# A change to a kernel

A Trainium2 kernel in raw Bass. Each change is traced through the code before it is run; then its result is given, and at the end why.

## The kernel

This version passes the check below. Parts that the changes do not touch are left out, as marked.

~~~python
from contextlib import ExitStack, contextmanager
import numpy as np
import concourse.bass as bass
from concourse import mybir
ALU = mybir.AluOpType
ACT = mybir.ActivationFunctionType
F32 = mybir.dt.float32
F32R = mybir.dt.float32r
AX_X = mybir.AxisListType.X
P = 128
B, T, D = 8, 256, 256
TOK = B * T
NT = TOK // P
KB = D // P
S = T // P
NH, DH = 16, 16
# ... lines 17 to 19 left out
def f32(ap):
    return ap.bitcast(F32)
def at_least(eng, semaphore, value):
    if not (isinstance(value, int) and value <= 0):
        eng.wait_ge(semaphore, value)
def upto(value, most):
    return min(value, most) if isinstance(value, int) else value
def split_product(pe, out, lhs, rhs, k_blocks):
    steps = [(a, c, k) for k in range(k_blocks) for a, c in ((0, 0), (0, 1), (1, 0))]
    for n, (a, c, k) in enumerate(steps):
        last = pe.matmul(out, lhs(a, k), rhs(c, k), start=(n == 0), stop=(n == len(steps) - 1))
# ... lines 31 to 33 left out
def shared_memory(nc, ctx):
# ... lines 35 to 37 left out
    m.ident = sb("ident", [P, P])
# ... lines 39 to 51 left out
    m.banks = ctx.enter_context(nc.psum_tensor("banks", [P, 8, 512], F32))
    return m
def attention_phase(nc, m, A, ctx, k, first_inputs):
# ... lines 55 to 60 left out
    sem = lambda name: nc.alloc_semaphore(f"a_{name}")
# ... lines 62 to 84 left out
    (x_rest, wt_here, g_here, w_here, id_zero, id_ready, half_ready, upper_ready, iota_done,
# ... lines 86 to 88 left out
     eps_done, rstd_done, row_done, mean_done, w_ready) = (
        sem(n) for n in
# ... lines 91 to 95 left out
    x_first = [sem(f"x{b}_here") for b in range(2)]
    first_here = sem("first_here")
# ... lines 98 to 185 left out
        last = NQ * B - 1
# ... lines 187 to 201 left out
    class Work:
        def __init__(self, maxima):
            self.maxima = maxima
        def level(self, b): pass
# ... lines 206 to 231 left out
        def add(self, b, s): pass
# ... lines 233 to 235 left out
    def _(sp):
# ... lines 237 to 254 left out
        for hb, part in enumerate(w2_lo):
            sp.dma_start(f32(part[:]), e_first("w2T", hb)).then_inc(first_here, 16)
        sp.wait_ge(first_here, 16 * (3 + KB + len(w2_lo)))
    @block.tensor
    def _(pe):
        class PE(Work):
# ... lines 261 to 283 left out
            def spread(self, b, half):
                pe.wait_ge(rr_ready, reached(b, half))
# ... lines 286 to 367 left out
    def _(act):
        class Act(Work):
            def copy_x(self, b):
                act.wait_ge(xt_in, b + 1)
                at_least(act, wt_in, b)
                act.activation(xt[:].rearrange("p k t -> p (k t)"), early, ACT.Copy).then_inc(xt_ready, 1)
            def copy_w(self, b):
# ... lines 375 to 378 left out
                act.activation(wt_x[:, b % 2].rearrange("p k t -> p (k t)"), early, ACT.Copy).then_inc(wt_ready, 1)
            def make_q(self, b, half):
# ... lines 381 to 384 left out
                act.wait_ge(u_ready, reached(b, half))
# ... lines 386 to 411 left out
            def turn_e(self, n):
                if self.maxima:
                    act.wait_ge(turned_in, n + 1)
                    at_least(act, av_done, n)
                    act.activation(turned[:], scores.rearrange("p i s t -> p (i s) t"), ACT.Copy).then_inc(turned_ready, 1)
            def take_out(self, n):
                act.wait_ge(av_done, n + 1)
                at_least(act, yraw_in, n - 1)
                act.activation(outt[:, n % 2, :], av(n), ACT.Copy).then_inc(outt_ready, 1)
            def copy_y(self, b):
                act.wait_ge(yt_in, b + 1)
                at_least(act, proj_in, b)
                act.activation(yt[:].rearrange("p k t -> p (k t)"), own, ACT.Copy).then_inc(yt_ready, 1)
# ... lines 425 to 427 left out
    def _(dve):
        class Dve(Work):
# ... lines 430 to 432 left out
            def level(self, b):
                if b < 2:
                    dve.wait_ge(x_first[b], 16)
                elif b == 2:
                    dve.wait_ge(x_rest, 16)
                self.aggregate(b)
# ... lines 439 to 453 left out
            def columns(self):
# ... lines 455 to 462 left out
                dve.tensor_tensor(gq_of[:, 0:1], gq_col[:], gq_of[:, 1:2], ALU.subtract).then_inc(col_ready, 1)
# ... lines 464 to 469 left out
            def then(self, ins):
                self.steps += 1
                ins.then_inc(prep, 1)
                dve.wait_ge(prep, self.steps)
# ... lines 474 to 477 left out
            def scale_u(self, b, half):
                dve.wait_ge(rr_in, reached(b, half))
# ... lines 480 to 534 left out
            def add(self, b, half):
                if half is None:
                    dve.wait_ge(proj_in, S * b + S)
                    two = m.x_res[:, S * b:S * b + S, :]
                    dve.tensor_tensor(two, two, own.rearrange("p (s c) -> p s c", s=S), ALU.add).then_inc(x1_done, 1)
                else:
                    dve.wait_ge(proj_in, S * b + S)
                    one = m.x_res[:, S * b + half, :]
                    dve.tensor_tensor(one, one, own[:, half * D:(half + 1) * D], ALU.add).then_inc(x1_done, 1)
# ... lines 544 to 564 left out
    def _(pool):
        class Pool(Work):
# ... lines 567 to 585 left out
            def root(self, b):
                pool.wait_ge(ms_ready, b + 1)
                for half in halves(b):
                    part = lambda tile: tile if half is None else tile.rearrange("p (s k h) -> p k s h", s=S, k=KB)[:, half]
                    pool.tensor_tensor(part(rr[:]), part(ms_eps[:]), part(m.neg_half[:, 0:S * NH]), ALU.pow).then_inc(rr_found, 1)
                    pool.wait_ge(rr_found, reached(b, half))
# ... lines 592 to 609 left out
        pool.memset(m.ident[:], 0.0).then_inc(id_zero, 1)
        pool.memset(m.neg_half[:], -0.5).then_inc(half_ready, 1)
        pool.wait_ge(id_zero, 1)
        pool.affine_select(out=m.ident[:], in_=m.ident[:], compare_op=ALU.not_equal, fill=1.0, base=0,
                           pattern=[[-1, P]], channel_multiplier=1).then_inc(id_ready, 1)
        pool.memset(m.ones[:], 1.0).then_inc(upper_ready, 1)
        pool.wait_ge(upper_ready, 1)
        pool.affine_select(out=m.upper[:], in_=m.ones[:], compare_op=ALU.is_ge, fill=0.0, base=-1,
                           pattern=[[1, P]], channel_multiplier=-1).then_inc(upper_ready, 1)
        pool.iota(ints["count_up"][:], [[1, P]], base=0, channel_multiplier=0).then_inc(iota_done, 1)
        pool.iota(ints["group_starts"][:], [[P, NT]], base=0, channel_multiplier=0).then_inc(iota_done, 1)
        pool.iota(ints["token"][:], [[0, 2], [P, NT]], base=-TOK, channel_multiplier=1).then_inc(iota_done, 1)
        pool.iota(ints["neg_row"][:], [[0, 1]], base=0, channel_multiplier=-1).then_inc(iota_done, 1)
        pool.iota(ints["f0"][:], [[1, 4]], base=-4, channel_multiplier=0).then_inc(iota_done, 1)
        pool.iota(ints["f1"][:], [[1, 8]], base=-8, channel_multiplier=0).then_inc(iota_done, 1)
        pool.iota(row_i[:], [[0, 1]], base=0, channel_multiplier=1).then_inc(row_done, 1)
        pool.memset(sixteenth[:], 1.0 / DH).then_inc(row_done, 1)
        pool.wait_ge(row_done, 2)
        pool.affine_select(out=sixteenth[:], in_=sixteenth[:], compare_op=ALU.is_ge, fill=0.0, base=0,
                           pattern=[[-DH, 8]], channel_multiplier=1).then_inc(mean_done, 1)
        pool.wait_ge(mean_done, 1)
        pool.affine_select(out=mean_of[:], in_=sixteenth[:], compare_op=ALU.is_ge, fill=0.0, base=DH - 1,
                           pattern=[[DH, 8]], channel_multiplier=-1).then_inc(mean_done, 1)
# ... lines 633 to 637 left out
        self.gated = gated
# ... lines 639 to 660 left out
def weight_units(v, k):
    AT_ONCE = 1024
    parts = []
    for his, los in zip(*k.weights):
        for hi, lo in zip(his, los):
            step = AT_ONCE // hi.shape[2]
            for e in range(0, v.experts, step):
                parts.append((hi[:, e:e + step, :], lo[:, e:e + step, :]))
    k.up_parts, k.all_parts = KB * v.experts * 2 * v.hidden // AT_ONCE, len(parts)
    def take_low(dve, n):
        hi, lo = parts[n]
        dve.wait_ge(k.hi_done, n + 1)
        dve.tensor_tensor(lo, f32(lo), f32(hi), ALU.subtract).then_inc(k.lo_done, 1)
    k.take_low = take_low
    return parts, take_low
class Ranking:
    def __init__(self, nc, m, v, k, ctx):
        E, NTL = v.experts, v.tiles
        I32, F16 = mybir.dt.int32, mybir.dt.float16
        sb = lambda name, shape, dt=F32: ctx.enter_context(nc.sbuf_tensor(f"{v.tag}k_{name}", shape, dt))
        sem = lambda name: nc.alloc_semaphore(f"{v.tag}k_{name}")
        self.m, self.v, self.k = m, v, k
        self.mx, self.oh, self.eq, self.imin = sb("mx", [P, 2, NT]), sb("oh", [P, 2, E, NT]), sb("eq", [P, E, NT]), sb("imin", [P, NT])
        self.lg2, self.both, self.ex = (sb(n, [P, E, NT]) for n in ("lg2", "both", "ex"))
        self.diff, self.ex2, self.total = (sb(n, [P, NT]) for n in ("diff", "ex2", "total"))
        self.count_of, self.before, self.upto_here, self.full, self.rank, self.picked = (
            sb(n, [P, E, NT]) for n in ("count", "before", "upto_here", "full", "rank", "picked"))
        self.zeros = sb("zeros", [P, E * NT])
        self.ne, self.group_end, self.base, self.groups_of = (sb(n, [P, E]) for n in ("ne", "group_end", "base", "groups_of"))
# ... lines 690 to 697 left out
        (self.step, self.exponentials_done, self.picks, self.ranked, self.rows_ready, self.counted, self.named, self.planed,
         self.zeros_ready, self.tiles_known, self.first_plane, self.numbered) = (
            sem(n) for n in "step exponentials_done picks ranked rows_ready counted named planed "
            "zeros_ready tiles_known first_plane numbered".split())
        self.upto_psum, self.count_psum = m.banks[:, 0, 0:E * NT], m.banks[:, 1, 0:E * NT]
        self.named_psum, self.plane_psum = m.banks[:, 2, 0:NTL], m.banks[:, 0, 0:NTL]
    def clear(self, pool):
        pool.memset(self.zeros[:], 0.0).then_inc(self.zeros_ready, 1)
    def lay_out(self, act):
        act.activation(self.token[:], self.m.token[:], ACT.Copy).then_inc(self.numbered, 1)
        act.activation(self.numbers[:], self.m.count_up[:].unsqueeze(2).broadcast_to([P, P, 2 * NT]),
                       ACT.Copy).then_inc(self.numbered, 1)
# ... lines 710 to 713 left out
    def negate(self, act):
        act.wait_ge(self.tiles_known, 1)
        act.activation(self.tile_plane[:], self.tile_oh[:, :, 0:NT], ACT.Copy, scale=-1.0).then_inc(self.first_plane, 1)
    def count(self, pe):
        flat = self.both[:].rearrange("p e t -> p (e t)")
        pe.wait_ge(self.ranked, 1)
        pe.matmul(self.upto_psum, self.m.upper[:], flat, start=True, stop=True)
        pe.matmul(self.count_psum, self.m.ones[:], flat, start=True, stop=True).then_inc(self.counted, 1)
    def list(self, pe):
        pe.wait_ge(self.rows_ready, 1)
        for j in range(2 * NT):
            last = pe.matmul(self.named_psum, self.row_oh[:, :, j], self.tile_tok[:, :, j],
                             start=(j == 0), stop=(j == 2 * NT - 1))
        last.then_inc(self.named, 1)
        pe.wait_ge(self.first_plane, 1)
        for j in range(NT):
            last = pe.matmul(self.plane_psum, self.row_oh[:, :, j], self.tile_plane[:, :, j],
                             start=(j == 0), stop=(j == NT - 1))
        last.then_inc(self.planed, 1)
    def Steps(self, dve):
        return RankSteps(self, dve)
class RankSteps:
    def __init__(self, rank, dve):
        self.k, self.m, self.v, self.t, self.dve, self.done = rank.k, rank.m, rank.v, rank, dve, 0
        E = rank.v.experts
# ... lines 739 to 741 left out
        self.flat = lambda t: t[:].rearrange("p e t -> p (e t)")
# ... lines 743 to 746 left out
    def choose(self, c):
# ... lines 748 to 754 left out
        if c == 0:
            then(dve.scalar_tensor_tensor(out=self.flat(t.lg2), in0=t.oh[:, 0].rearrange("p e t -> p (e t)"), scalar=-3e38,
                                          in1=self.flat(self.k.logits), op0=ALU.mult, op1=ALU.add))
    def pair(self):
        t, dve = self.t, self.dve
        dve.tensor_tensor(t.both[:], t.oh[:, 0], t.oh[:, 1], ALU.add).then_inc(t.ranked, 1)
        dve.tensor_tensor(t.diff[:], t.mx[:, 1, :], t.mx[:, 0, :], ALU.subtract)
        dve.tensor_tensor(t.eq[:], self.k.logits[:], self.over_e(t.mx[:, 0, :]), ALU.subtract).then_inc(t.picks, 1)
    def place(self):
        t, dve, then, over_e, over_t, flat = self.t, self.dve, self.then, self.over_e, self.over_t, self.flat
        dve.wait_ge(t.counted, 1)
        dve.wait_ge(t.zeros_ready, 1)
        then(dve.tensor_copy(flat(t.count_of), t.count_psum))
        then(dve.tensor_tensor_scan(flat(t.upto_here), flat(t.count_of), t.zeros[:], 0.0, ALU.add, ALU.add))
        then(dve.tensor_tensor(t.before[:], t.upto_here[:], t.count_of[:], ALU.subtract))
        then(dve.tensor_tensor(t.ne[:], t.upto_here[:, :, NT - 1], t.before[:, :, 0], ALU.subtract))
        then(dve.tensor_tensor(t.full[:], over_t(t.ne[:]), over_e(self.m.group_starts[:]), ALU.is_gt))
        then(dve.tensor_reduce(t.groups_of[:], t.full[:], AX_X, ALU.add))
        then(dve.tensor_tensor_scan(t.group_end[:], t.groups_of[:], t.zeros[:, 0:self.v.experts], 0.0, ALU.add, ALU.add))
        then(dve.tensor_tensor(t.base[:], t.group_end[:], t.groups_of[:], ALU.subtract))
        then(dve.scalar_tensor_tensor(out=t.base[:], in0=t.base[:], scalar=float(P), in1=t.before[:, :, 0],
                                      op0=ALU.mult, op1=ALU.subtract))
    def positions(self):
        t, dve, then, flat = self.t, self.dve, self.then, self.flat
        then(dve.tensor_tensor(flat(t.rank), t.upto_psum, flat(t.before), ALU.add))
        then(dve.tensor_tensor(t.rank[:], t.rank[:], self.over_t(t.base[:]), ALU.add))
        for c in range(2):
            then(dve.tensor_tensor(t.picked[:], t.rank[:], t.oh[:, c], ALU.mult))
# ... lines 783 to 806 left out
    def rows(self):
# ... lines 808 to 813 left out
        then(dve.scalar_tensor_tensor(out=t.unused[:], in0=t.plane_psum, scalar=float(TOK), in1=t.unused[:],
                                      op0=ALU.mult, op1=ALU.subtract))
# ... lines 816 to 818 left out
    def weigh(self):
        t, dve, then, weight = self.t, self.dve, self.then, self.k.weight
        dve.wait_ge(t.exponentials_done, 2)
        if self.v.gated == "all":
# ... lines 823 to 827 left out
def first_front(nc, m, v, k, ctx, block):
    E, HS = v.experts, k.shared_hidden
    HSB = HS // P
    sb = lambda name, shape, dt=F32: ctx.enter_context(nc.sbuf_tensor(f"{v.tag}r_{name}", shape, dt))
    sem = lambda name: nc.alloc_semaphore(f"{v.tag}r_{name}")
    th, s1, h = (sb(n, [P, 2, HSB * S * P]) for n in ("th", "s1", "h"))
    xt = sb("xt", [P, B, KB, S * P])
    xn, spare = sb("xn", [P, NT, D]), sb("spare", [1, D])
    (xn_ready, xt_in, xt_ready, logits_in, logits_ready, spare_zero, up_done, th_done, s1_done, h_done, down_done, added) = (
        sem(n) for n in "xn_ready xt_in xt_ready logits_in logits_ready spare_zero up_done th_done s1_done h_done "
        "down_done added".split())
    k.stored, k.hi_done, k.lo_done = (sem(n) for n in "stored hi_done lo_done".split())
# ... lines 840 to 846 stand in the diff
    result = m.banks[:, 7, :]
    @block.sync
    def _(sp):
        sp.wait_ge(spare_zero, 1)
        sp.dma_start(k.xn_dram[TOK:TOK + 1], spare[:]).then_inc(k.stored, 16)
        for b in range(B):
# ... lines 853 to 856 left out
    def _(pool):
        pool.memset(spare[:], 0.0).then_inc(spare_zero, 1)
        rank.clear(pool)
    @block.tensor
    def _(pe):
        def turn(b):
            pe.wait_ge(xn_ready, b + 1)
            at_least(pe, xt_ready, b - 1)
            for kb in range(KB):
                for s in range(S):
                    last = pe.transpose(m.banks[:, b % 2, (kb * S + s) * P:(kb * S + s + 1) * P],
                                        xn[:, S * b + s, kb * P:(kb + 1) * P], m.ident[:])
            last.then_inc(xt_in, 1)
        def gates(b):
            pe.wait_ge(xt_ready, b + 1)
            for s in range(S):
                at = (S * b + s) * E
                for kb in range(KB):
                    last = pe.matmul(m.banks[:, 2, at:at + E], xt[:, b, kb, s * P:(s + 1) * P], k.gate[:, kb, :],
                                     start=(kb == 0), stop=(kb == KB - 1))
            last.then_inc(logits_in, 1)
        def up(c):
            at_least(pe, h_done, c - 1)
            for j, bank in enumerate((glu(c), lin(c))):
                for hb in range(HSB):
                    col = j * HS + hb * P
                    for kb in range(KB):
                        last = pe.matmul(bank[:, hb * S * P:(hb + 1) * S * P], k.s13[:, kb, col:col + P], xt[:, c, kb, :],
                                         start=(kb == 0), stop=(kb == KB - 1))
            last.then_inc(up_done, 1)
        def down(c):
            pe.wait_ge(h_done, c + 1)
            at_least(pe, added, c)
            for s in range(S):
                for hb in range(HSB):
                    last = pe.matmul(result[:, s * D:(s + 1) * D], h[:, c % 2, hb * S * P + s * P:hb * S * P + (s + 1) * P],
                                     k.s2[:, hb, :], start=(hb == 0), stop=(hb == HSB - 1))
            last.then_inc(down_done, 1)
        turn(0)
# ... lines 896 to 916 stand in the diff
    def _(act):
        def take_x(b):
            act.wait_ge(xt_in, b + 1)
            act.activation(xt[:, b].rearrange("p k t -> p (k t)"), m.banks[:, b % 2, :], ACT.Copy).then_inc(xt_ready, 1)
        def take_high(n):
            hi, lo = parts[n]
            act.activation(hi, f32(lo), ACT.Copy).then_inc(k.hi_done, 1)
        def tanh(c):
            act.wait_ge(up_done, c + 1)
            at_least(act, s1_done, c - 1)
            act.activation(th[:, c % 2], glu(c), ACT.Tanh, scale=v.slope / 2).then_inc(th_done, 1)
        act.preload_act_table(ACT.Exp)
        take_x(0)
# ... lines 930 to 947 stand in the diff
        for c in range(5, B):
            tanh(c)
    @block.vector
    def _(dve):
        def norm(b):
            for t in range(S * b, S * b + S):
                last = dve.tensor_scalar(xn[:, t, :], m.x_res[:, t, :], m.mv[:, t, 0:1], m.rstd[:, t:t + 1],
                                         ALU.subtract, ALU.mult)
            last.then_inc(xn_ready, 1)
        def gated(c):
            dve.wait_ge(th_done, c + 1)
            dve.scalar_tensor_tensor(out=s1[:, c % 2], in0=th[:, c % 2], scalar=1.0, in1=glu(c), op0=ALU.add,
                                     op1=ALU.mult).then_inc(s1_done, 1)
            dve.wait_ge(s1_done, c + 1)
            at_least(dve, down_done, c - 1)
            dve.scalar_tensor_tensor(out=h[:, c % 2], in0=s1[:, c % 2], scalar=0.5, in1=lin(c), op0=ALU.mult,
                                     op1=ALU.mult).then_inc(h_done, 1)
        def add(c):
            two = m.x_res[:, S * c:S * c + S, :]
            dve.wait_ge(down_done, c + 1)
# ... lines 968 to 992 stand in the diff
        steps.tables()
        gated(5)
# ... lines 995 to 1005 stand in the diff
def second_front(nc, m, v, k, ctx, block):
    E = v.experts
    sem = lambda name: nc.alloc_semaphore(f"{v.tag}r_{name}")
    logits_ready = sem("logits_ready")
# ... lines 1010 to 1045 stand in the diff
                          k.gate_b[:].unsqueeze(2).broadcast_to([P, E, NT]), ALU.add).then_inc(logits_ready, 1)
        dve.wait_ge(logits_ready, 1)
        steps = rank.Steps(dve)
        steps.choose(0)
        steps.choose(1)
        steps.pair()
        steps.place()
        steps.positions()
        steps.tables()
        steps.experts()
        for n in range(AT_ROWS):
            take_low(dve, n)
        steps.rows()
        for n in range(AT_ROWS, k.up_parts):
            take_low(dve, n)
        steps.weigh()
def expert_phase(nc, m, v, k, ctx, block, A, r):
    HB, NTL, HID = v.hb, v.tiles, v.hidden
    GB, YB, SCATTER_LAG = 6, 8, 3
    sb = lambda name, shape, dt=F32: ctx.enter_context(nc.sbuf_tensor(f"{v.tag}x_{name}", shape, dt))
    sem = lambda name: nc.alloc_semaphore(f"{v.tag}x_{name}")
# ... lines 1067 to 1073 left out
    (xt_in_psum, xth, xtl, up_done, hb1_done, th_done, s1_done, h_done, ht_in_psum, hth, htl, down_done, y_done) = (
        sem(n) for n in
        "xt_in_psum xth xtl up_done hb1_done th_done s1_done h_done ht_in_psum hth htl down_done y_done".split())
    up_read = hb1_done if v.lin_bias else h_done
    gathered = [sem(f"gathered{z}") for z in range(GB)]
    scattered = [sem(f"scattered{z}") for z in range(YB)]
    r_loaded, decay_grown, sign_done, r_edges = (sem(n) for n in "r_loaded decay_grown sign_done r_edges".split())
    PREPARE_FROM = 4
    U = 2 * HID // 512
    up_banks = lambda t: m.banks[:, U * (t % 2):U * (t % 2) + U, :].rearrange("p b n -> p (b n)")
    glu = lambda t: up_banks(t)[:, 0:HID]
    lin = lambda t: up_banks(t)[:, HID:2 * HID]
    x_turned = lambda t: m.banks[:, 4 + t % 2, 0:D]
    h_turned = m.banks[:, 6, 0:HID]
    y_banks = (7, 3) if U == 1 else (7,)
    y_psum = lambda t: m.banks[:, y_banks[t % len(y_banks)], 0:D]
    def schedule(w):
# ... lines 1091 to 1093 left out
        w.up(0)
        w.pick(1)
        w.turn_x(2)
        for t in range(NTL):
            if t + 1 < NTL:
                w.up(t + 1)
# ... lines 1100 to 1104 left out
            if t > 0:
                w.down(t - 1)
        w.down(NTL - 1)
    @block.gpsimd
    def _(pool):
# ... lines 1110 to 1118 left out
        for t in range(NTL + SCATTER_LAG):
# ... lines 1120 to 1126 left out
            if r and t == SCATTER_LAG:
# ... lines 1128 to 1130 left out
                pool.tensor_tensor(r.cen_same[:], m.ident[:], r.mean_of[:], ALU.subtract)
        for z in range(YB):
            pool.wait_ge(scattered[z], 16 * ((NTL - z + YB - 1) // YB))
    if r:
        @block.sync
        def _(sp):
            column = lambda name: A[name].rearrange("(k p) -> p k", p=P)
            sp.wait_ge(y_done, 1)
            for i, n in enumerate("kvr"):
# ... lines 1140 to 1142 left out
            for i, n in enumerate("kvro"):
# ... lines 1144 to 1146 left out
    def _(pe):
        class PE:
            expert = {}
            def turn_x(self, t):
                pe.wait_ge(gathered[t % GB], 16 * (t // GB + 1))
                at_least(pe, xtl, t - 1)
                for kb in range(KB):
                    last = pe.transpose(x_turned(t)[:, kb * P:(kb + 1) * P], xg[:, t % GB, kb * P:(kb + 1) * P], m.ident[:])
# ... lines 1155 to 1157 left out
            def up(self, t):
                e = bass.ds(self.expert[t], 1)
                pe.wait_ge(xth, t + 1)
                pe.wait_ge(xtl, t + 1)
                at_least(pe, up_read, t - 1)
                if t == 0:
                    pe.wait_ge(k.hi_done, k.up_parts)
                    pe.wait_ge(k.lo_done, k.up_parts)
                xt = (xt_hi, xt_lo)
                for u in range(U):
                    out, cols = up_banks(t)[:, u * 512:(u + 1) * 512], slice(u * 512, (u + 1) * 512)
                    steps = [(kb, c, a) for kb in range(KB) for c in range(2) for a in range(2 - c)]
                    for i, (kb, c, a) in enumerate(steps):
                        last = pe.matmul(out, xt[a][:, t % 2, kb * P:(kb + 1) * P], k.weights[c][0][kb][:, e, cols],
# ... lines 1172 to 1177 stand in the diff
                    last = pe.transpose(h_turned[:, hb * P:(hb + 1) * P], h[:, t % 2, hb * P:(hb + 1) * P], m.ident[:])
                last.then_inc(ht_in_psum, 1)
            def down(self, t):
                e = bass.ds(self.expert.pop(t), 1)
# ... lines 1182 to 1190 stand in the diff
                steps = [(hb, c, a) for hb in range(HB) for c in range(2) for a in range(2 - c)]
                for i, (hb, c, a) in enumerate(steps):
                    last = pe.matmul(y_psum(t), ht[a][:, t % 2, hb * P:(hb + 1) * P], k.weights[c][1][hb][:, e, :],
                                     start=(i == 0 and not v.lin_bias), stop=(i == len(steps) - 1))
                last.then_inc(down_done, 1)
        pe.wait_ge(*k.experts_known)
        schedule(PE())
    @block.scalar
    def _(act):
        class Act:
            def pick(self, t): pass
            def turn_x(self, t):
                act.wait_ge(xt_in_psum, t + 1)
                at_least(act, up_done, t - 1)
                act.activation(xt_hi[:, t % 2, :], x_turned(t), ACT.Copy).then_inc(xth, 1)
            def tanh(self, t):
                at_least(act, s1_done, t - 1)
                if v.lin_bias:
                    act.wait_ge(hb1_done, t + 1)
                    act.activation(th[:, t % 2, :], hb1[:, t % 2, 0:HID], ACT.Tanh, scale=v.slope / 2).then_inc(th_done, 1)
                else:
                    act.wait_ge(up_done, t + 1)
                    act.activation(th[:, t % 2, :], glu(t), ACT.Tanh, scale=v.slope / 2).then_inc(th_done, 1)
            def up(self, t):
                if t == 0 or not v.lin_bias:
                    self.tanh(t)
            def turn_h(self, t):
                act.wait_ge(ht_in_psum, t + 1)
                at_least(act, down_done, t - 1)
                act.activation(ht_hi[:, t % 2, :], h_turned, ACT.Copy, scale=0.5).then_inc(hth, 1)
                if v.lin_bias and t + 1 < NTL:
                    self.tanh(t + 1)
            def down(self, t):
                act.wait_ge(down_done, t + 1)
                at_least(act, scattered[t % YB], 16 * (t // YB))
                act.activation(yout[:, t % YB, :], y_psum(t), ACT.Copy).then_inc(y_done, 1)
                if r and t == PREPARE_FROM - 1:
                    act.wait_ge(r_loaded, 16 * 11)
                    act.activation(r.grown[:], r.decay[:], ACT.Exp).then_inc(decay_grown, 1)
        schedule(Act())
    @block.vector
    def _(dve):
        class Dve:
            expert = {}
            def pick(self, t):
                if v.lin_bias:
                    self.expert[t] = dve.value_load(k.expert_of[0:1, t:t + 1], min_val=0, max_val=v.experts - 1)
            def turn_x(self, t):
# ... lines 1239 to 1246 stand in the diff
                at_least(dve, h_done, t - 1)
                dve.scalar_tensor_tensor(out=s1[:, t % 2, :], in0=th[:, t % 2, :], scalar=1.0, in1=glu_part, op0=ALU.add,
                                         op1=ALU.mult).then_inc(s1_done, 1)
                dve.wait_ge(s1_done, t + 1)
                at_least(dve, ht_in_psum, t - 1)
                dve.scalar_tensor_tensor(out=h[:, t % 2, :], in0=lin_part, scalar=float(v.lin_bias), in1=s1[:, t % 2, :],
                                         op0=ALU.add, op1=ALU.mult).then_inc(h_done, 1)
            def up(self, t):
                if v.lin_bias:
                    e = bass.ds(self.expert.pop(t), 1)
                    dve.wait_ge(up_done, t + 1)
                    at_least(dve, h_done, t - 1)
                    dve.tensor_tensor(hb1[:, t % 2, :], up_banks(t), k.b1[:, e, :].rearrange("p e n -> p (e n)"),
                                      ALU.add).then_inc(hb1_done, 1)
                    if t == 0:
                        self.gated(t)
                else:
                    self.gated(t)
            def turn_h(self, t):
                dve.wait_ge(hth, t + 1)
                at_least(dve, down_done, t - 1)
                dve.scalar_tensor_tensor(out=ht_lo[:, t % 2, :], in0=h_turned, scalar=0.5, in1=f32(ht_hi[:, t % 2, :]),
                                         op0=ALU.mult, op1=ALU.subtract).then_inc(htl, 1)
                if v.lin_bias and t + 1 < NTL:
                    self.gated(t + 1)
            def down(self, t):
                if r:
                    self.prepare(t - PREPARE_FROM)
            def prepare(self, n):
# ... lines 1276 to 1282 left out
                elif 1 <= n <= 3 * KB:
# ... lines 1284 to 1289 left out
                elif 3 * KB < n <= 4 * KB:
# ... lines 1291 to 1295 left out
def planes_phase(nc, m, v, k, out, ctx, block):
    sb = lambda name, shape, dt=F32: ctx.enter_context(nc.sbuf_tensor(f"{v.tag}c_{name}", shape, dt))
    sem = lambda name: nc.alloc_semaphore(f"{v.tag}c_{name}")
    y = sb("y", [P, 2, NT, D])
    here = [[sem(f"here{c}{b}") for b in range(B)] for c in range(2)]
    first_added, added, stored = (sem(n) for n in "first_added added stored".split())
    rows = lambda dram, b: dram[S * P * b:S * P * (b + 1)].rearrange("(s p) d -> p s d", p=P)
    def all_scattered(eng):
        for semaphore, value in zip(k.scattered, k.scatters):
            eng.wait_ge(semaphore, value)
# ... lines 1306 to 1331 left out
def rwkv_memory(nc, ctx):
    EB = KB
    r = Names()
    sb = lambda name, shape, dt=F32: ctx.enter_context(nc.sbuf_tensor("r_" + name, shape, dt))
# ... lines 1336 to 1342 left out
def rwkv_phase(nc, m, r, k, ctx, block, A, v, later):
# ... lines 1344 to 1346 left out
    sb = lambda name, shape, dt=F32: ctx.enter_context(nc.sbuf_tensor("r_" + name, shape, dt))
    sem = lambda name: nc.alloc_semaphore("r_" + name)
    y = sb("y", [P, 2, YB * S, D])
    y_at = lambda b: slice(b % YB * S, b % YB * S + S)
# ... lines 1351 to 1368 left out
    done = {n: sem(n) for n in names.split()}
    here = [[sem(f"here{c}{b}") for b in range(B)] for c in range(2)]
    later_here, bias_here, bias_zero, bias_high, bias_low = (
        sem(n) for n in "later_here bias_here bias_zero bias_high bias_low".split())
    flat = lambda t: t.rearrange("p e t -> p (e t)")
    top, k_in = kt[:, 1], kt[:, 0, :, 0:T]
    bank = lambda n: m.banks[:, n, :]
    late_bank = lambda c: bank(2 * (c % 2))
    def schedule(w):
        def front(b):
            w.turn(b)
            w.take_x(b)
# ... lines 1381 to 1396 left out
        for b in range(B):
# ... lines 1398 to 1409 left out
            w.clamp(b)
            if b > 0:
                w.add_shift(b - 1)
                w.project(b - 1)
                w.deviate(b - 1)
            if b > 0 and b + 2 < B:
# ... lines 1416 to 1423 stand in the diff
                w.weigh(b + 3)
# ... lines 1425 to 1430 stand in the diff
            if b + 3 < B:
                w.gather_up(b + 3)
            if b > 0:
                w.add(b - 1)
            if B - 3 <= b < B - 1:
                w.late_norm(2 * (b - B + 3))
# ... lines 1437 to 1444 left out
        w.level(B - 2)
# ... lines 1446 to 1454 left out
        w.level(B - 1)
# ... lines 1456 to 1458 left out
    class Work:
# ... lines 1460 to 1464 left out
        def turn(self, b): pass
        def take_x(self, b): pass
# ... lines 1467 to 1482 left out
        def add(self, b): pass
        def level(self, b): pass
# ... lines 1485 to 1488 left out
    def _(sp):
        for semaphore, value in zip(k.scattered, k.scatters):
            sp.wait_ge(semaphore, value)
# ... lines 1492 to 1495 left out
        for b in range(B):
# ... lines 1497 to 1504 left out
            elif b == YB:
                sp.dma_start(later.b1[:], wide("b1", P)).then_inc(later_here, 16)
            elif b == YB + 1:
                for hb in range(v.hb):
                    sp.dma_start(f32(w2_lo[hb][:]), e_first("w2T", hb)).then_inc(later_here, 16)
            elif b > YB + 1:
# ... lines 1511 to 1521 left out
    def _(pe):
        class PE(Work):
            def turn(self, b):
                pe.wait_ge(done["xn_ready"], b + 1)
                at_least(pe, done["xt_ready"], b)
                for kb in range(KB):
                    for s in range(S):
                        last = pe.transpose(bank(0)[:, (kb * S + s) * P:(kb * S + s + 1) * P],
                                            xn[:, s, kb * P:(kb + 1) * P], m.ident[:])
                last.then_inc(done["xt_in_psum"], 1)
# ... lines 1532 to 1575 left out
            def late_turn(self, c):
# ... lines 1577 to 1581 left out
                for kb in range(KB):
                    for s in range(S):
                        last = pe.transpose(late_bank(c)[:, (kb * S + s) * P:(kb * S + s + 1) * P],
                                            late_x(c)[:, s, kb * P:(kb + 1) * P], m.ident[:])
# ... lines 1586 to 1600 left out
    def _(act):
        class Act(Work):
# ... lines 1603 to 1616 left out
            def take_x(self, b):
                act.wait_ge(done["xt_in_psum"], b + 1)
                at_least(act, done["v_done"], b - 1)
                act.activation(xt[:, b % 2, :, 1:T + 1], bank(0).rearrange("p (k t) -> p k t", k=KB),
                               ACT.Copy).then_inc(done["xt_ready"], 1)
            def products(self, b):
                act.wait_ge(done["r_done"], b + 1)
                at_least(act, done["s1_done"], b)
                act.activation(flat(th[:]), bank(3), ACT.Tanh, scale=0.5).then_inc(done["th_done"], 1)
# ... lines 1626 to 1628 left out
                act.activation(flat(s1[:, b % 2]), flat(th[:]), ACT.Copy, bias=1.0).then_inc(done["s1_done"], 1)
                act.wait_ge(done["k_done"], b + 1)
                at_least(act, done["less_done"], b)
                act.activation(k_in, bank(1).rearrange("p (e t) -> p e t", e=EB), ACT.Copy).then_inc(done["k_ready"], 1)
# ... lines 1633 to 1638 left out
                act.activation(flat(vs[:]), bank(2), ACT.Copy).then_inc(done["v_ready"], 1)
            def square(self, b):
                act.wait_ge(done["centred"], b + 1)
                at_least(act, done["var_done"], b)
                act.activation(flat(sq[:]), bank(4), ACT.Square).then_inc(done["sq_done"], 1)
# ... lines 1644 to 1664 left out
            def late_turn(self, c):
                act.wait_ge(done["late_in"], c + 1)
                at_least(act, done["late_logits"], c - 1)
                act.activation(xt[:, c % 2, :, 1:T + 1], late_bank(c).rearrange("p (k t) -> p k t", k=KB),
                               ACT.Copy).then_inc(done["late_xt"], 1)
# ... lines 1670 to 1672 left out
    def _(dve):
        class Dve(Work):
# ... lines 1675 to 1710 left out
            def falls(self, b):
                dve.wait_ge(done["top_done"], b + 1)
                at_least(dve, done["sc_done"], b)
                dve.tensor_tensor(less[:], kt[:, :, :, 0:T], kt[:, 1:2, :, 1:T + 1].broadcast_to([P, 2, EB, T]),
                                  ALU.subtract).then_inc(done["less_done"], 1)
            def gap(self, b):
                dve.wait_ge(done["ku_ready"], b + 1)
                at_least(dve, done["rel_done"], b)
                dve.tensor_tensor(dif[:], ku[:], top[:, :, 0:T], ALU.subtract).then_inc(done["dif_done"], 1)
# ... lines 1720 to 1739 left out
            def gate(self, b):
# ... lines 1741 to 1744 left out
                dve.tensor_tensor(flat(rw[:]), bank(4), flat(s1[:, b % 2]), ALU.mult).then_inc(done["rw_done"], 1)
# ... lines 1746 to 1753 left out
            def add(self, b):
                dve.wait_ge(done["out_done"], b + 1)
                dve.wait_ge(done["rstd_done"], b + 1)
                dve.wait_ge(done["shift_added"], b + 1)
                for s in range(S):
                    x_t = m.x_res[:, S * b + s, :]
                    last = dve.scalar_tensor_tensor(out=x_t, in0=bank(6)[:, s * D:(s + 1) * D], scalar=rstd[:, s:s + 1],
                                                    in1=x_t, op0=ALU.mult, op1=ALU.add)
                last.then_inc(done["x_done"], 1)
                dve.wait_ge(done["x_done"], b + 1)
                for t in range(S * b, S * b + S):
                    last = dve.bn_stats(m.bn6[:, t, :], m.x_res[:, t, :])
                last.then_inc(done["bn_done"], 1)
            def level(self, b):
                two = slice(S * b, S * b + S)
                dve.wait_ge(done["bn_done"], b + 1)
                for t in range(S * b, S * b + S):
                    last = dve.bn_aggr(m.mv[:, t, :], m.bn6[:, t, :])
                last.then_inc(done["aggr_done"], 1)
                dve.wait_ge(done["aggr_done"], b + 1)
                dve.tensor_scalar(less_mean[:, two], m.mv[:, two, 0], -1.0, None, ALU.mult)
                dve.tensor_scalar(m.var_eps[:, two], m.mv[:, two, 1], LN_EPS, None, ALU.add).then_inc(done["eps_done"], 1)
        schedule(Dve())
    @block.gpsimd
    def _(pool):
        class Pool(Work):
# ... lines 1780 to 1809 left out
            def level(self, b):
                two = slice(S * b, S * b + S)
                pool.wait_ge(done["eps_done"], b + 1)
                pool.tensor_tensor(m.rstd[:, two], m.var_eps[:, two], m.neg_half[:, 0:S], ALU.pow).then_inc(done["next_rstd"], 1)
                pool.wait_ge(done["next_rstd"], b + 1)
                pool.tensor_tensor(neg_mean[:, two], less_mean[:, two], m.rstd[:, two], ALU.mult).then_inc(done["next_mean"], 1)
# ... lines 1816 to 1836 left out
    before = nc.snapshot_sems()
# ... lines 1838 to 1904 left out
~~~

## The check

Each version is built for the chip and then run in the instruction-level simulator with its race detector on. The run must end, and the outputs must be finite and agree with the reference within bounds. A version can fail by a data race, a semaphore race, a deadlock, NaN or inf, wrong values, a read of memory that it has not written, or a refusal by the build. The simulator fills memory that was never written with NaN and refuses most reads of bytes that still belong to an earlier tile.

## Change 1, to the kernel above

~~~diff
--- before.py
+++ after.py
@@ -840,7 +840,6 @@
     k.all_stored = 16 * (B + 1)
     rank = Ranking(nc, m, v, k, ctx)
     parts, take_low = weight_units(v, k)
-    k.later_parts = ()
     k.all_known = ((k.hi_done, k.all_parts), (k.lo_done, k.all_parts))
     glu = lambda c: m.banks[:, 3 + 2 * (c % 2), :]
     lin = lambda c: m.banks[:, 4 + 2 * (c % 2), :]
@@ -896,21 +895,20 @@
         turn(1)
         gates(0)
         up(0)
-        for b in range(2, B):
-            turn(b)
-            gates(b - 1)
-        gates(B - 1)
-        up(1)
-        down(0)
-        up(2)
-        down(1)
-        rank.count(pe)
-        for c in range(2, 5):
+        for c in range(3):
+            for b in (2 * c + 2, 2 * c + 3):
+                turn(b)
+                gates(b - 1)
             up(c + 1)
+            if c == 2:
+                gates(B - 1)
             down(c)
-        rank.list(pe)
-        for c in range(5, B - 1):
+        for c in range(3, B - 1):
             up(c + 1)
+            if c == 3:
+                rank.count(pe)
+            elif c == 5:
+                rank.list(pe)
             down(c)
         down(B - 1)
     @block.scalar
@@ -930,18 +928,26 @@
         take_high(0)
         take_x(1)
         take_high(1)
-        take_high(2)
         tanh(0)
-        for b in range(2, B):
-            take_x(b)
-            take_high(b + 1)
+        for n in (2, 3):
+            take_x(n)
+            take_high(n)
+        take_high(4)
         tanh(1)
+        take_high(5)
+        take_x(4)
+        take_high(6)
+        take_x(5)
+        take_high(7)
+        take_high(8)
+        tanh(2)
+        take_high(9)
+        take_x(6)
+        take_high(10)
+        take_x(7)
         rank.lay_out(act)
-        tanh(2)
+        tanh(3)
         rank.exponentials(act)
-        take_high(9)
-        tanh(3)
-        take_high(10)
         take_high(11)
         tanh(4)
         rank.negate(act)
@@ -968,25 +974,28 @@
             dve.tensor_tensor(two, two, result.rearrange("p (s c) -> p s c", s=S), ALU.add).then_inc(added, 1)
         for b in range(B):
             norm(b)
-        for n in range(3):
+        take_low(dve, 0)
+        gated(0)
+        for n in range(1, 5):
             take_low(dve, n)
-        gated(0)
-        for n in range(3, 8):
+        gated(1)
+        add(0)
+        for n in range(5, 8):
+            take_low(dve, n)
+        gated(2)
+        add(1)
+        for n in range(8, 10):
             take_low(dve, n)
         dve.wait_ge(logits_in, B)
         dve.tensor_copy(k.logits[:], m.banks[:, 2, 0:NT * E].rearrange("p (t e) -> p e t", e=E)).then_inc(logits_ready, 1)
         dve.wait_ge(logits_ready, 1)
         steps = rank.Steps(dve)
         steps.choose(0)
-        gated(1)
-        add(0)
         steps.choose(1)
         steps.pair()
-        gated(2)
-        add(1)
-        steps.place()
         gated(3)
         add(2)
+        steps.place()
         steps.positions()
         gated(4)
         add(3)
@@ -995,11 +1004,11 @@
         add(4)
         steps.experts()
         steps.rows()
+        take_low(dve, 10)
         gated(6)
         add(5)
         steps.weigh()
-        for n in range(8, 12):
-            take_low(dve, n)
+        take_low(dve, 11)
         gated(7)
         add(6)
         add(7)
@@ -1010,36 +1019,67 @@
     k.stored, k.hi_done, k.lo_done = None, sem("hi_done"), sem("lo_done")
     rank = Ranking(nc, m, v, k, ctx)
     parts, take_low = weight_units(v, k)
-    AT_ROWS = 2
-    k.later_parts = ()
+    AT_ROWS, BEFORE_LIST = 2, 2
     down_parts = parts[k.up_parts:]
-    down_high, down_low = sem("down_high"), sem("down_low")
+    down_high, down_left, down_low, neg_zero, neg_ready = (
+        sem(n) for n in "down_high down_left down_low neg_zero neg_ready".split())
     k.all_known = ((down_high, len(down_parts)), (down_low, len(down_parts)))
+    neg_ident = ctx.enter_context(nc.sbuf_tensor(f"{v.tag}r_neg_ident", [P, P], F32))
+    flat = lambda part: f32(part).rearrange("p e n -> p (e n)")
+    left = lambda n: (m.banks[:, 4:6, :] if n == 1 else m.banks[:, 6:8, :]).rearrange("p b n -> p (b n)")
     @block.gpsimd
     def _(pool):
         rank.clear(pool)
-        for n, (hi, lo) in enumerate(down_parts):
-            pool.wait_ge(down_high, n + 1)
-            pool.tensor_tensor(lo, f32(lo), f32(hi), ALU.subtract).then_inc(down_low, 1)
+        pool.memset(neg_ident[:], 0.0).then_inc(neg_zero, 1)
+        pool.wait_ge(neg_zero, 1)
+        pool.affine_select(out=neg_ident[:], in_=neg_ident[:], compare_op=ALU.not_equal, fill=-1.0, base=0,
+                           pattern=[[-1, P]], channel_multiplier=1).then_inc(neg_ready, 1)
     @block.tensor
     def _(pe):
+        def take_left(n):
+            hi, lo = down_parts[n]
+            pe.wait_ge(down_high, n + 1)
+            at_least(pe, down_low, (0, 0, 1, 3)[n])
+            for half in range(2):
+                cols = slice(512 * half, 512 * half + 512)
+                pe.matmul(left(n)[:, cols], m.ident[:], flat(lo)[:, cols], start=True, stop=False)
+                last = pe.matmul(left(n)[:, cols], neg_ident[:], flat(hi)[:, cols], start=False, stop=True)
+            last.then_inc(down_left, 1)
         rank.count(pe)
+        pe.wait_ge(neg_ready, 1)
+        for n in range(BEFORE_LIST):
+            take_left(n)
         rank.list(pe)
+        for n in range(BEFORE_LIST, len(down_parts)):
+            take_left(n)
     @block.scalar
     def _(act):
         def take_high(n):
             hi, lo = parts[n]
             act.activation(hi, f32(lo), ACT.Copy).then_inc(k.hi_done, 1)
+        def down_to_high(n):
+            hi, lo = down_parts[n]
+            act.activation(hi, f32(lo), ACT.Copy).then_inc(down_high, 1)
+        def down_to_low(n):
+            act.wait_ge(down_left, n + 1)
+            act.activation(down_parts[n][1].rearrange("p e n -> p (e n)"), left(n), ACT.Copy).then_inc(down_low, 1)
         act.preload_act_table(ACT.Exp)
-        for hi, lo in down_parts:
-            act.activation(hi, f32(lo), ACT.Copy).then_inc(down_high, 1)
+        down_to_high(0)
+        down_to_high(1)
         rank.lay_out(act)
         rank.exponentials(act)
-        for n in range(AT_ROWS + 2):
+        down_to_high(2)
+        down_to_low(0)
+        down_to_high(3)
+        take_high(0)
+        down_to_low(1)
+        rank.negate(act)
+        for n in range(1, 5):
             take_high(n)
-        rank.negate(act)
-        for n in range(AT_ROWS + 2, k.up_parts):
+        down_to_low(2)
+        for n in range(5, k.up_parts):
             take_high(n)
+        down_to_low(3)
     @block.vector
     def _(dve):
         dve.tensor_tensor(k.logits[:], m.banks[:, 3, 0:NT * E].rearrange("p (t e) -> p e t", e=E),
@@ -1172,6 +1212,9 @@
                                          start=(i == 0), stop=(i == len(steps) - 1))
                 last.then_inc(up_done, 1)
             def turn_h(self, t):
+                if t == 0:
+                    for semaphore, value in k.all_known:
+                        pe.wait_ge(semaphore, value)
                 pe.wait_ge(h_done, t + 1)
                 at_least(pe, htl, t)
                 for hb in range(HB):
@@ -1182,9 +1225,6 @@
                 pe.wait_ge(hth, t + 1)
                 pe.wait_ge(htl, t + 1)
                 at_least(pe, y_done, t + 1 - len(y_banks))
-                if t == 0:
-                    for semaphore, value in k.all_known:
-                        pe.wait_ge(semaphore, value)
                 ht = (ht_hi, ht_lo)
                 if v.lin_bias:
                     pe.matmul(y_psum(t), m.ones_r[:], k.b2[:, e, :], start=True, stop=False)
@@ -1239,8 +1279,6 @@
                 dve.wait_ge(xth, t + 1)
                 at_least(dve, up_done, t - 1)
                 dve.tensor_tensor(xt_lo[:, t % 2, :], x_turned(t), f32(xt_hi[:, t % 2, :]), ALU.subtract).then_inc(xtl, 1)
-                if 0 < t <= len(k.later_parts):
-                    k.take_low(dve, k.later_parts[t - 1])
             def gated(self, t):
                 glu_part, lin_part = (hb1[:, t % 2, 0:HID], hb1[:, t % 2, HID:2 * HID]) if v.lin_bias else (glu(t), lin(t))
                 dve.wait_ge(th_done, t + 1)
@@ -1416,8 +1454,6 @@
                 w.stats(b + 2)
             if b + 2 < B:
                 w.root(b + 2)
-            if b > 1:
-                w.level(b - 2)
             if b + 2 < B:
                 w.norm(b + 2)
             if b + 3 < B:
@@ -1425,6 +1461,8 @@
             if b + 1 < B:
                 w.products(b + 1)
             w.scan(b)
+            if b > 1:
+                w.level(b - 2)
             if b > 0:
                 w.vary(b - 1)
             w.divide(b)
~~~

### Trace

**1. The hunks.**
- `first_front` setup: `k.later_parts` is dropped.
- `first_front` PE: turns, gates, ups and downs are interleaved, and `rank.count` and `rank.list` move (banks 0 to 7).
- `first_front` ACT: `take_x`, `take_high`, `tanh`, `lay_out` and `exponentials` are reordered.
- `first_front` DVE: `take_low`, `gated`, `add` and the ranking steps are reordered.
- `second_front`: the Pool subtraction becomes PE matmuls with `m.ident` and the new `neg_ident` into banks 4 to 7. ACT copies back to `lo`. New semaphores are `down_left`, `neg_zero` and `neg_ready`.
- `expert_phase`: the `k.all_known` waits move from `down(0)` to `turn_h(0)`, and the `later_parts` take is removed.
- rwkv schedule: `level(b - 2)` moves after `scan(b)`.

**2. First front, order per engine.**
- PE: turn0, turn1, gates0, up0 | turn2, gates1, turn3, gates2, up1, down0 | turn4, gates3, turn5, gates4, up2, down1 | turn6, gates5, turn7, gates6, up3, gates7, down2 | up4, count, down3 | up5, down4 | up6, list, down5 | up7, down6, down7.
- ACT: x0, hi0, x1, hi1, tanh0, x2, hi2, x3, hi3, hi4, tanh1, hi5, x4, hi6, x5, hi7, hi8, tanh2, hi9, x6, hi10, x7, lay_out, tanh3, exponentials, hi11, tanh4, negate, tanh5 to tanh7.
- `take_high` runs 0 to 11 once each, so `hi_done` n + 1 still names part n. `take_low` on DVE also runs 0 to 11 once each.

**3. Does that order deadlock?**
- DVE low1 to low4 need `hi_done` 5. hi4 stands before tanh1 and after x3, which needs only turn3, before up1. Satisfied.
- turn4 stands behind down0, which needs `h_done` 1 from gated(0). gated(0) precedes every later wait on DVE.
- low5 to low7 need hi7, behind x5 and turn5, behind down0 only.
- add(0) needs down0. turn6 is behind down1, which needs `h_done` 2 and `added` 1, that is gated(1) and add(0). Both stand before low5.
- low8 and low9 need hi9, after tanh2 (`up_done` 3, up2 done).
- `logits_in` 8 needs gates7, behind up3 (`h_done` 2) and x7. gates7 stands before down2, which needs `added` 2, already given by add(1).

**4. Later trips.**
- `pair` raises `ranked`. gated(3) needs tanh3 (up3, `s1_done` 2). add(2) needs down2 (`h_done` 3).
- `place` waits `counted`. count is behind up4 (`h_done` 3) and ahead of down3, so it is reached.
- gated(4) needs tanh4, behind `exponentials`, whose wait lines are left out; `picks` is raised by `pair`.
- negate waits `tiles_known`, whose increment is left out. ACT has negate before tanh5, and DVE has `tables` before gated(5), both as in the passing order, so it must come by `tables`.
- list is behind up6 (`h_done` 5) and ahead of down5. `rows` precedes add(5) on DVE, and add(4) needs only down4. low10 and low11 find hi10 and hi11 already issued ahead of anything blocked. No cycle.

**5. First-front memory.** Could count write banks 0 and 1 while ACT still reads x6 or x7? gates(7) made PE wait `xt_ready` 8, so no. list overwrites bank 2 after the logits copy, since `rows_ready` follows `logits_ready` on DVE. `plane_psum` in bank 0 follows positions' read through `tiles_known` and `first_plane`.

up(c) reads `xt[:, c]`: up1 follows gates2 (`xt_ready` 3), up3 follows gates6, up4 follows gates7. up(c) reuses banks of c - 2 under `h_done` c - 1, after both tanh and gated have read them. `result` in bank 7 is guarded by `added` c.

**6. Second front, shapes.** Twelve first-front parts give E × HID = 2048. The four-entry tuple and `down_to_high(3)` need four down parts in the second. Its own sizes are left out; the iotas of 4 and 8 and the two `y_banks` cases fit 4 × 512 and 8 × 256, both giving eight up and four down parts. A part is `[P, 4, 256]`, 1024 columns. Each matmul half covers 512 fp32, one bank, as the Trainium skill's PSUM page demands. `neg_ident` adds 512 bytes per partition.

**7. Is the arithmetic right?** `memset` 0, then `not_equal` with fill -1.0, gives minus identity, ordered by `neg_zero`. PE waits `neg_ready`. Both operands are F32 by bitcast. `start=True` with lo, then `start=False` with -hi, gives lo - hi, and each bank holds one group at a time, so no other group's clear intervenes. The ACT copy writes the unbitcast `lo`, in the dtype the Pool subtraction wrote before.

**8. Bank reuse in `take_left`.** n = 0 uses banks 6 and 7. n = 1 uses 4 and 5. n = 2 uses 6 and 7 after `down_low` 1, when copy 0 has read them. n = 3 uses 6 and 7 after `down_low` 3, when copy 2 has read them. Every `take_left` waits `down_high` n + 1, and ACT overwrites `lo` only after `down_left` n + 1, attached to the last matmul, so no PE read is outstanding. Earlier rwkv uses of banks 4 to 7: count waits `ranked`, behind the second front's DVE logits read; DVE's bank 6 reads in `add` come before it.

**9. Second-front deadlock.** ACT: high0, high1, lay_out, exponentials, high2, low0 (PE take_left(0), after count), high3, hi0, low1 (take_left(1), before list), negate, hi1 to hi4, low2 (take_left(2), after list, which needs negate already issued), remaining hi, low3. take_left(3) needs `down_low` 3 and `down_high` 4, both earlier on ACT. DVE `take_low(1)` before `rows` needs hi1, behind negate, which needs only `tables`. All drain.

**10. Expert-phase hand-over.** Does `turn_x(0)` overwrite bank 4 while copy 1 reads it? take_left(3), earlier on PE, waited `down_low` 3, so copies 0 to 2 are complete. Copy 3 may still read banks 6 and 7. `h_turned` is bank 6 and y uses bank 7, and `turn_h(0)` now waits `down_low` 4 before its first transpose. down(0) waits `hth`, which depends on turn_h(0), so bank 7 and the weights are covered as well. Up banks stay within 0 to 3. The moved wait is therefore needed and present. In the first phase `lo_done` 12 comes from DVE ahead of its expert code.

**11. `level` move.** level(b - 2) waits `bn_done` b - 1, raised by add(b - 2) in trip b - 1. For b = 2, add(0) ran in trip 1; for b = 7, add(5) ran in trip 6. The call order on all engines is shared, so counters stay ordered. late_norm(0) at b = 5 still follows level(3). The bodies of `scan` and `norm` are left out; the columns of `level` belong to batch b - 2.

**12. Forecast.** No fault was met. The riskiest access is `turn_h(0)` writing bank 6 against ACT's last copy out of banks 6 and 7, closed by the moved `k.all_known` loop. Remaining doubt lies in left-out lines and the second front's part count. The forecast is a pass.

Verdict before the run: it passes the check (chance of passing: 85 in 100).

### Result

The version passed the check. It also gave the right result on a Trainium2 chip.

## Why change 1 passed

A near version failed with a data race:

~~~text
PsumBankConflict: PSUM bank conflict (core 0): PE WRITE(banks) and the earlier Activation READ(banks) both use PSUM bank 4, partitions 0-31, and nothing orders them: the earlier instruction is Activation instruction #507 and engine PE is only synchronized with Activation instructions through #503.
Prior Instruction I-12399 : ACT Activation wait:S[f1r_down_left]>=3 out=[dt.float32r@f1_w2_lo1_set:[[2048, 128], [1, 1024]]] in=[dt.float32@banks_set+2048:[[4096, 128], [1, 1024]], 0, 1, 0] func=ActivationFunctionType.Copy  update:S[f1r_down_low]++1
[cut]
~~~

From that version to this one:

~~~diff
--- before.py
+++ after.py
@@ -1027,5 +1027,5 @@
     neg_ident = ctx.enter_context(nc.sbuf_tensor(f"{v.tag}r_neg_ident", [P, P], F32))
     flat = lambda part: f32(part).rearrange("p e n -> p (e n)")
-    left = lambda n: m.banks[:, 4 + 2 * (n % 2):6 + 2 * (n % 2), :].rearrange("p b n -> p (b n)")
+    left = lambda n: (m.banks[:, 4:6, :] if n == 1 else m.banks[:, 6:8, :]).rearrange("p b n -> p (b n)")
     @block.gpsimd
     def _(pool):
@@ -1040,5 +1040,5 @@
             hi, lo = down_parts[n]
             pe.wait_ge(down_high, n + 1)
-            at_least(pe, down_low, n - 1)
+            at_least(pe, down_low, (0, 0, 1, 3)[n])
             for half in range(2):
                 cols = slice(512 * half, 512 * half + 512)
@@ -1213,4 +1213,7 @@
                 last.then_inc(up_done, 1)
             def turn_h(self, t):
+                if t == 0:
+                    for semaphore, value in k.all_known:
+                        pe.wait_ge(semaphore, value)
                 pe.wait_ge(h_done, t + 1)
                 at_least(pe, htl, t)
@@ -1223,7 +1226,4 @@
                 pe.wait_ge(htl, t + 1)
                 at_least(pe, y_done, t + 1 - len(y_banks))
-                if t == 0:
-                    for semaphore, value in k.all_known:
-                        pe.wait_ge(semaphore, value)
                 ht = (ht_hi, ht_lo)
                 if v.lin_bias:
~~~

The change makes ACT copy `left(n)` out of PSUM banks 4 to 7 at the end of the second front, and the expert phase then lets PE write `x_turned(t)`, that is `m.banks[:, 4 + t % 2, 0:D]`. `turn_x(0)` waits only `gathered`, and its `at_least` on `xtl` is empty, so neither counts ACT copies 2 and 3. Where one of these reads bank 4, something earlier on PE must.

In the near version `left(2)` lay in banks 4 and 5, and `take_left(3)` waited `down_low` for `n - 1`, that is 2. Only copies 0 and 1 were known to be done. The message names the ACT copy that waits `down_left` >= 3, which is copy 2, reading bank 4. PE was synchronized only through Activation #503 and the copy is #507. The PE write is likely the first transpose of `turn_x(0)`; the message does not print it.

Here only n = 1 uses banks 4 and 5, and `(0, 0, 1, 3)[n]` makes PE wait `down_low` 3 before `take_left(3)`. Copies 0, 1 and 2 are then read out, copy 1 among them, and bank 4 is free. The 3 is also what lets n = 3 reuse banks 6 and 7 after copy 2. The deciding rule is the Trainium skill's PSUM page: two engines may not use one bank and quadrant at once, so order by bank.

The trace in hindsight. The forecast was right. Steps 8 and 10 decided it: `take_left(3)` waits `down_low` 3, so bank 4 is free for `turn_x(0)`. 

Step 12 ranked bank 6 as riskiest, while the near run broke at bank 4, which step 10 had closed. Step 10's "therefore needed" is unproved: `h_done` already descends from `tanh(0)`, queued on ACT behind copy 3. Not run.

Step 6 guessed the second front's sizes. The message's row of 2048 elements with 1024 per copy, in `w2_lo1`, fits 8 experts with D = 256, two blocks and four down parts. Steps 4 and 11 rested on left-out lines for `tables`, `scan` and `norm`; the pass met no fault there.

To carry over. When a phase ends with one engine copying results out of PSUM, check for each bank that the next phase's first PE write is ordered, directly or through a chain of waits, after the last copy from that bank, not merely after the copy that frees the next slot.
